# A change to a kernel

A Trainium2 kernel in Tile. Each change is traced through the code before it is run; then its result is given, and at the end why.

## The inputs

The reference program's inputs, by name, type and shape:

~~~text
x: float32 [32, 100, 128]
ctx_1024: float32 [32, 1444, 128]
mask_Bx1xSxS2_ik1: int32 [32, 1, 100, 1444]
mask_BxSxS2_ik1: int32 [32, 100, 1444]
mask_B_ik0: int32 [32]
g_xattn: float32 [4]
g_ffn: float32 [4]
L0_xattn_Wq: float32 [128, 128]
L0_xattn_bq: float32 [128]
L0_xattn_Wk: float32 [128, 128]
L0_xattn_bk: float32 [128]
L0_xattn_Wv: float32 [128, 128]
L0_xattn_bv: float32 [128]
L0_xattn_Wo: float32 [128, 128]
L0_xattn_bo: float32 [128]
L0_ffn_router_w: float32 [8, 128]
L0_ffn_rg: float32 [8, 128, 512]
L0_ffn_ru: float32 [8, 128, 512]
L0_ffn_rd: float32 [8, 512, 128]
L0_ffn_sg: float32 [128, 1024]
L0_ffn_su: float32 [128, 1024]
L0_ffn_sd: float32 [1024, 128]
L1_xattn_W_v: float32 [8, 8]
L1_xattn_W_o: float32 [128, 128]
L1_ffn_gw: float32 [128, 32]
L1_ffn_gb: float32 [32]
L1_ffn_w1: float32 [32, 128, 64]
L1_ffn_b1: float32 [32, 64]
L1_ffn_w3: float32 [32, 128, 64]
L1_ffn_b3: float32 [32, 64]
L1_ffn_w2: float32 [32, 64, 128]
L1_ffn_b2: float32 [32, 128]
L1_ffn_sw1: float32 [128, 128]
L1_ffn_sb1: float32 [128]
L1_ffn_sw3: float32 [128, 128]
L1_ffn_sb3: float32 [128]
L1_ffn_sw2: float32 [128, 128]
L1_ffn_sb2: float32 [128]
L2_xattn_Wq: float32 [128, 128]
L2_xattn_bq: float32 [128]
L2_xattn_Wk: float32 [128, 128]
L2_xattn_bk: float32 [128]
L2_xattn_Wv: float32 [128, 128]
L2_xattn_bv: float32 [128]
L2_xattn_ln_gamma: float32 [128]
L2_xattn_ln_beta: float32 [128]
L2_ffn_router_w: float32 [8, 128]
L2_ffn_gate_w: float32 [8, 352, 128]
L2_ffn_up_w: float32 [8, 352, 128]
L2_ffn_down_w: float32 [8, 128, 352]
L3_xattn_Wq: float32 [128, 128]
L3_xattn_Wk: float32 [128, 128]
L3_xattn_Wv: float32 [128, 128]
L3_xattn_Wo: float32 [128, 128]
L3_ffn_W_r: float32 [128, 128]
L3_ffn_W_k: float32 [128, 128]
L3_ffn_W_v: float32 [128, 128]
L3_ffn_mu_r: float32 [128]
L3_ffn_mu_k: float32 [128]
~~~

## The kernel

This version passes the check below. Parts that the changes do not touch are left out, as marked.

~~~python
from contextlib import ExitStack
import concourse.bass as bass
import concourse.tile as tile
from concourse import mybir
# ... lines 5 to 10 stand in the diff
PSUM = bass.MemoryType.PSUM
P = 128
B, S, D = 32, 100, 128
S2 = 1444
NQ = 4
QTR = S2 // NQ
# ... lines 17 to 23 stand in the diff
LN_EPS = 1e-5
F32_EPS = 1.1920928955078125e-07
NEG = -3.0e38
# ... lines 27 to 40 stand in the diff
    def __init__(self, tc, ctx, ins, out):
        self.tc, self.nc, self.ins, self.out = tc, tc.nc, ins, out
        nc = self.nc
        keep = ctx.enter_context(tc.tile_pool(name="keep", bufs=1))
        self.stat = ctx.enter_context(tc.tile_pool(name="stat", bufs=2))
        self.small = ctx.enter_context(tc.tile_pool(name="small", bufs=4))
        self.x = keep.tile([S, B, D], F32, name="x")
        nc.sync.dma_start(self.x, ins["x"].rearrange("b s d -> s b d"))
        self.cst = keep.tile([P, NCONST], F32, name="cst")
        nc.sync.dma_start(self.cst, ins["cst"])
        self.cols = keep.tile([P, NCOLS], F32, name="cols")
        nc.sync.dma_start(self.cols, ins["cols"])
        self.rows = keep.tile([P, NROWS], F32, name="rows")
        nc.sync.dma_start(self.rows, ins["rows"].partition_broadcast(P))
        lens = keep.tile([P, B], I32, name="lens")
        nc.sync.dma_start(lens, ins["lens"].partition_broadcast(P))
        self.lens = keep.tile([P, B], F32, name="lens_f")
        nc.vector.tensor_copy(self.lens, lens)
        self.tg = keep.tile([P, 8], F32, name="tg")
        nc.scalar.activation(self.tg, self.row("g_xattn", 8), AF.Tanh)
        self.ones = keep.tile([S, S], F32, name="ones")
        nc.vector.memset(self.ones, 1.0)
        self.mv = keep.tile([S, B, 2], F32, name="mv")
        self.ident = self.const("ident")
        for b in range(B):
            self.moments(b)
    def col(self, name, i=0):
        o, _ = COLS[name]
        return self.cols[:, o + i : o + i + 1]
    def row(self, name, n=None, p=P):
        o, w = ROWS[name]
        return self.rows[:p, o : o + (n or w)]
    def const(self, name, p=P):
        o, w = CONSTS[name]
        return self.cst[:p, o : o + w]
    def gate_x(self, layer):
        return self.tg[:S, layer : layer + 1]
    def gate_f(self, layer):
        return self.tg[:S, 4 + layer : 5 + layer]
    def load(self, pool, name, shape, src=None):
        t = pool.tile(shape, F32, name=f"w_{name}")
        self.nc.gpsimd.dma_start(t, self.ins[name] if src is None else src)
        return t
    def moments(self, b):
        st = self.small.tile([S, 6], F32, name="bnst")
        self.nc.vector.bn_stats(st, self.x[:, b, :])
        self.nc.vector.bn_aggr(self.mv[:, b, :], st)
    def inv_sqrt(self, var, eps, tag, scale=1.0):
        nc = self.nc
        v = self.stat.tile([S, B], F32, name=f"{tag}_v")
        nc.vector.tensor_scalar(v, var, scale, eps, ALU.mult, ALU.add)
        nc.scalar.activation(v, v, AF.Sqrt)
        r = self.stat.tile([S, B], F32, name=f"{tag}_r")
        nc.vector.reciprocal(r, v)
        return r
    def normed(self, b, rstd):
        xn = self.small.tile([S, D], F32, name="xn")
        self.nc.vector.tensor_scalar(
# ... lines 99 to 105 stand in the diff
            once, two, sp, ptp = pool("one", 1), pool("two", 2), pool("s", 8), pool("pt", 4)
            ps_s, ps_t = pool("pss", 4, space=PSUM), pool("pst", 2, space=PSUM)
            ps_v, ps_m = pool("psv", 1, space=PSUM), pool("psm", 1, space=PSUM)
            rstd = self.inv_sqrt(self.mv[:, :, 1], LN_EPS, "ln")
            gate = self.gate_x(layer)
# ... lines 111 to 148 stand in the diff
                xt = two.tile([P, S], F32, name="xt")
# ... lines 150 to 184 stand in the diff
                        nc.tensor.matmul(
                            pv[: KT[t], t - t0, :], ct[:, t * P : t * P + KT[t]], w["v"],
                            start=True, stop=True,
                        )
                    full = 4 if KT[t0 + 3] == P else 3
                    parts = [(P, t0, t0 + full)]
# ... lines 191 to 311 stand in the diff
                    evacuate(ex[:, :full, :], pt[:, :full, :])
                    if full < 4:
                        evacuate(ex[: KT[-1], 3, :], pt[: KT[-1], 3, :])
                    for t in range(t0, t0 + 4):
                        nc.tensor.matmul(
                            po, ex[: KT[t], t - t0, :], st["v"][: KT[t], t, :],
                            start=(t == 0), stop=(t == NT - 1),
                        )
                    yield
                dn = self.small.tile([S, 1], F32, name="dn1")
                nc.vector.scalar_tensor_tensor(
                    dn, st["neg"], 1e38, st["den"], ALU.is_lt, ALU.mult
                )
# ... lines 325 to 347 stand in the diff
        for b in range(B):
            st = self.small.tile([S, 6], F32, name="bnst")
            nc.vector.bn_stats(st, cx[:, b, :])
            nc.vector.bn_aggr(mv[:, b, :], st)
        rstd = self.inv_sqrt(mv[:, :, 1], LN_EPS, "cln")
        for b0 in range(0, B, GB):
            t = pool.tile([S, GB, D], F32, name="cn")
            for b in range(b0, b0 + GB):
                nc.vector.tensor_scalar(
                    t[:, b - b0, :], cx[:, b, :], mv[:, b, 0:1], rstd[:, b : b + 1], ALU.subtract, ALU.mult
                )
            spread = lambda r: r.unsqueeze(1).to_broadcast([S, GB, D])
            nc.gpsimd.tensor_tensor(t, t, spread(self.row("gamma", p=S)), ALU.mult)
            nc.gpsimd.tensor_tensor(t, t, spread(self.row("beta", p=S)), ALU.add)
            xs = self.x[:, b0 : b0 + GB, :]
            nc.vector.scalar_tensor_tensor(xs, t, gate, xs, ALU.mult, ALU.add)
            for b in range(b0, b0 + GB):
                self.moments(b)
    def ffn_pools(self, layer, es):
        pool = lambda n, k, **kw: es.enter_context(
            self.tc.tile_pool(name=f"f{layer}_{n}", bufs=k, **kw)
        )
        self.f1, self.f2, self.f3 = pool("one", 1), pool("two", 2), pool("three", 3)
        self.pg, self.pu = pool("pg", 2, space=PSUM), pool("pu", 2, space=PSUM)
        self.po, self.pm = pool("po", 2, space=PSUM), pool("pm", 2, space=PSUM)
    def misc(self):
        return self.pm.tile([P, 512], F32, name="misc", tag="m")
    def normed_t(self, squares=None):
        nc = self.nc
        rstd = self.inv_sqrt(self.mv[:, :, 1], LN_EPS, "ln")
        xt = self.f1.tile([P, B * S], F32, name="xt")
        for g in range(NG):
            ps = self.misc()
            for i in range(GB):
                b = g * GB + i
                xn = self.normed(b, rstd)
                nc.tensor.transpose(ps[:, i * S : (i + 1) * S], xn, self.ident[:S, :S])
                if squares is not None:
                    sq = self.small.tile([S, D], F32, name="sq")
# ... lines 387 to 389 left out
    def router(self, xt, wr, n):
# ... lines 391 to 393 left out
        for b0 in range(0, B, nb):
            ps = self.misc()
# ... lines 396 to 402 left out
    def spread(self, t, g, n):
# ... lines 404 to 416 left out
    def top_k(self, pool, s, g, n, k, tag):
# ... lines 418 to 421 left out
        for i in range(k):
# ... lines 423 to 432 left out
            if i < k - 1:
                flat = lambda t: t.rearrange("p g n -> p (g n)")
# ... lines 435 to 446 left out
        ps = self.misc()
# ... lines 448 to 451 left out
    def add_back(self, layer, g, ot, last=False):
        nc = self.nc
        ps = self.misc()
# ... lines 455 to 468 left out
        todo = None
# ... lines 470 to 494 left out
    def ffn0(self, w):
        nc = self.nc
        E, K, CAP = 8, 2, int(1.25 * B * S / 8)
# ... lines 498 to 513 left out
            cnt = self.f1.tile([S, B * E], F32, name="cnt")
# ... lines 515 to 555 left out
    def ffn1(self, w):
        nc = self.nc
        E, K, G, KG = 32, 4, 8, 4
        N = E // G
        with ExitStack() as es:
# ... lines 561 to 563 left out
            with self.tc.tile_pool(name="f1_route", bufs=1) as rp:
# ... lines 565 to 581 left out
            for g in range(NG):
                cols = slice(g * GT, (g + 1) * GT)
# ... lines 584 to 600 left out
    def ffn2(self, w):
        nc = self.nc
        E, CH = 8, [(0, 128), (128, 128), (256, 96)]
        with ExitStack() as es:
            self.ffn_pools(2, es)
            xt = self.normed_t()
            lg = self.router(xt, w["r"], E)
            wt = self.weights_t(self.top_k(self.f1, lg, B, E, 1, "t2"), E)
            for g in range(NG):
                xg = xt[:, g * GT : (g + 1) * GT]
                own = {}
                def unit(e, i, g=g, xg=xg, own=own):
# ... lines 613 to 617 left out
                    at, n = CH[i]
# ... lines 619 to 626 left out
    def ffn3(self, w):
        nc = self.nc
        with ExitStack() as es:
            self.ffn_pools(3, es)
            xt = self.normed_t()
            rest = self.f1.tile([P, 2], F32, name="rest")
            o = COLS["mu_r"][0]
            nc.vector.tensor_scalar(rest, self.cols[:, o : o + 2], -1.0, 1.0, ALU.mult, ALU.add)
            for g in range(NG):
# ... lines 636 to 638 left out
                for i, mu in enumerate(("mu_r", "mu_k")):
                    m = self.f2.tile([P, GB, S], F32, name=mu)
                    nc.gpsimd.memset(m[:, :, 0:1], 0.0)
                    nc.vector.tensor_scalar(
                        m[:, :, 1:], x3[:, :, : S - 1], rest[:, i : i + 1], None, ALU.mult
                    )
                    mf = m.rearrange("p b t -> p (b t)")
                    nc.vector.scalar_tensor_tensor(mf, xg, self.col(mu), mf, ALU.mult, ALU.add)
# ... lines 647 to 655 left out
                nc.vector.tensor_tensor(ka, ka, ka, ALU.mult)
                v = self.po.tile([P, GT], F32, name="out")
                nc.tensor.matmul(v, w["v"], ka, start=True, stop=True)
                ot = self.f2.tile([P, GT], F32, name="ot")
                nc.vector.tensor_tensor(ot, rs, v, ALU.mult)
                self.add_back(3, g, ot, last=True)
@with_exitstack
def tile_gated_cross_attention_stack(ctx: ExitStack, tc: tile.TileContext, ins: dict, out: bass.AP):
    m = Model(tc, ctx, ins, out)
    def weights(layer, attention, ffn):
# ... lines 666 to 673 stand in the diff
            "sel8": ("sel8", [8, 8, P], None),
            "sg": ("F0_sg", [P, 1024], None),
            "su": ("F0_su", [P, 1024], None),
            "sd": ("F0_sd", [P, 8, P], ins["F0_sd"].rearrange("(c p) h -> p c h", p=P)),
            "rg": ("F0_rg", [P, 8, 512], ins["F0_rg"].rearrange("e d i -> d e i")),
# ... lines 679 to 689 stand in the diff
            "w3": ("F1_w3", [P, 2048], None),
            "w2": ("F1_w2", [P, 16, P], None),
            "b2": ("F1_b2", [32, P], None),
            "sw1": ("F1_sw1", sq, None),
# ... lines 694 to 700 stand in the diff
            "r": ("F2_r", [P, 8], None),
            "sel8": ("sel8", [8, 8, P], None),
            "gate": ("F2_gate", [P, 8, 352], None),
# ... lines 704 to 724 stand in the diff
            o[h * DK : (h + 1) * DK, h * DK : (h + 1) * DK] = w.T
        return o
    a = {
        "x": i["x"],
        "ctxT": i["ctx_1024"].transpose(0, 2, 1),
        "mask1": i["mask_Bx1xSxS2_ik1"],
        "mask2": i["mask_BxSxS2_ik1"],
        "lens": i["mask_B_ik0"],
    }
# ... lines 734 to 751 stand in the diff
    a["F1_gw"] = i["L1_ffn_gw"]
    a["F1_w1"] = i["L1_ffn_w1"].transpose(1, 0, 2).reshape(D, 2048)
    a["F1_w3"] = i["L1_ffn_w3"].transpose(1, 0, 2).reshape(D, 2048)
    a["F1_w2"] = i["L1_ffn_w2"].reshape(16, P, D).transpose(1, 0, 2)
    a["F1_b2"] = i["L1_ffn_b2"]
    for n in ("sw1", "sw3", "sw2"):
        a[f"F1_{n}"] = i[f"L1_ffn_{n}"]
    a["F2_r"] = i["L2_ffn_router_w"].T
    a["F2_gate"] = i["L2_ffn_gate_w"].transpose(2, 0, 1)
    a["F2_up"] = i["L2_ffn_up_w"].transpose(2, 0, 1)
    down = np.zeros((8, 384, D), i["L2_ffn_down_w"].dtype)
    down[:, :352] = i["L2_ffn_down_w"].transpose(0, 2, 1)
    a["F2_down"] = down.reshape(8, 3, P, D).transpose(2, 0, 1, 3)
    for n in "rkv":
        a[f"F3_{n}"] = i[f"L3_ffn_W_{n}"].T
    cst = np.zeros((P, NCONST), np.float32)
    cst[:, 0:128] = np.eye(P)
    cst[:, 128:132] = (np.arange(P)[:, None] % 32) // DK == np.arange(NSET)
    cst[:S, 132:232] = np.triu(np.ones((S, S)))
    cst[:, 232:264] = np.arange(32, 0, -1)
    a["cst"] = cst
    a["sel8"] = np.repeat(np.eye(8, dtype=np.float32)[:, :, None], P, 2)
    a["sel32"] = np.repeat(np.eye(32, dtype=np.float32), 64, 1).reshape(32, 16, P)
    return {k: np.ascontiguousarray(v) for k, v in a.items()}
def kernel(**inputs):
# ... lines 777 to 780 left out
    ins = {
# ... lines 782 to 789 left out
~~~

## The check

Each version is built for the chip and then run in the instruction-level simulator with its race detector on. The run must end, and the outputs must be finite and agree with the reference within bounds. A version can fail by a data race, a semaphore race, a deadlock, NaN or inf, wrong values, a read of memory that it has not written, or a refusal by the build. The simulator fills memory that was never written with NaN and refuses most reads of bytes that still belong to an earlier tile. Tile gives a tile its slot at its first write; tiles of one tag take their slots in the order in which the code first writes them, while other ready work may be reordered; a deadlock over slots is found when the kernel is built.

## Change 1, to the kernel above

~~~diff
--- before.py
+++ after.py
@@ -5,6 +5,7 @@
 from concourse._compat import with_exitstack
 F32 = mybir.dt.float32
 I32 = mybir.dt.int32
+BF16 = mybir.dt.bfloat16
 AF = mybir.ActivationFunctionType
 ALU = mybir.AluOpType
 AX = mybir.AxisListType
@@ -17,7 +18,10 @@
 NT = -(-S2 // P)
 KT = [min(P, S2 - t * P) for t in range(NT)]
 NSET, NCG, DK = 4, 4, 8
-VPAD = D + 32 - DK
+VC = 32 + DK
+VW = NCG * VC + DK
+NCH = 3
+CH = [0, 482, 964, S2]
 GB = 4
 NG = B // GB
 GT = GB * S
@@ -27,14 +31,14 @@
 COLS = {
     "L0_bq": (0, 1), "L0_bk": (1, 1), "L2_bq": (2, 1), "L2_bk": (3, 1),
     "L1_sb1": (4, 1), "L1_sb3": (5, 1), "L1_sb2": (6, 1), "mu_r": (7, 1), "mu_k": (8, 1),
-    "L1_b1": (9, 16), "L1_b3": (25, 16),
+    "L1_b1": (9, 16), "L1_b3": (25, 16), "L0_bv": (41, 1),
 }
-NCOLS = 41
+NCOLS = 42
 ROWS = {
-    "L0_bv": (0, 128), "L0_bo": (128, 128), "L2_bv": (256, 128), "gamma": (384, 128),
-    "beta": (512, 128), "L1_gb": (640, 32), "g_xattn": (672, 4), "g_ffn": (676, 4),
+    "L0_bo": (0, 128), "L2_bv": (128, 128), "gamma": (256, 128), "beta": (384, 128), "L1_gb": (512, 32),
+    "g_xattn": (544, 4), "g_ffn": (548, 4),
 }
-NROWS = 680
+NROWS = 552
 CONSTS = {"ident": (0, 128), "qmask": (128, 4), "tri": (132, 100), "rev": (232, 32)}
 NCONST = 264
 class Model:
@@ -99,7 +103,314 @@
             xn, self.x[:, b, :], self.mv[:, b, 0:1], rstd[:, b : b + 1], ALU.subtract, ALU.mult
         )
         return xn
-    def attention(self, layer, w, scale, bq=None, bk=None, bv=None, bo=None, one_head=False):
+    def heads_attention(self, layer, w, scale, bq=None, bk=None, bv=None, bo=None):
+        nc, tc = self.nc, self.tc
+        E = mybir.EngineType
+        with ExitStack() as es:
+            pool = lambda n, k, **kw: es.enter_context(tc.tile_pool(name=f"a{layer}_{n}", bufs=k, **kw))
+            once, two, three, xp = pool("one", 1), pool("two", 2), pool("three", 3), pool("ex", 3)
+            ps, pvp = pool("ps", 7, space=PSUM), pool("pv", 1, space=PSUM)
+            bank = lambda n, dt=F32: ps.tile([P, 512 if dt == F32 else 1024], dt, name=n, tag="s")
+            rstd = self.inv_sqrt(self.mv[:, :, 1], LN_EPS, "ln")
+            gate = self.gate_x(layer)
+            qm = once.tile([P, NSET, S], F32, name="qm")
+            nc.vector.tensor_scalar(
+                qm, self.const("qmask").unsqueeze(2).to_broadcast([P, NSET, S]), scale, None, ALU.mult
+            )
+            oneb = once.tile([P, P], BF16, name="oneb")
+            nc.vector.memset(oneb, 1.0)
+            idb = once.tile([P, P], BF16, name="idb")
+            nc.vector.tensor_copy(idb, self.ident)
+            vts = [once.tile([P, NT, VW], F32, name=f"v{i}") for i in range(2)]
+            for v in vts:
+                nc.gpsimd.memset(v, 1.0)
+            mxs = [once.tile([S, NSET, P], BF16, name=f"mexp{i}") for i in range(2)]
+            for m in mxs:
+                nc.gpsimd.memset(m, 0.0)
+            if layer == 3:
+                iota = once.tile([P, S2], F32, name="iota")
+                nc.gpsimd.iota(
+                    iota, [[1, S2]], base=0, channel_multiplier=0, allow_small_or_imprecise_dtypes=True
+                )
+                key = once.tile([P, NT], F32, name="key")
+                nc.gpsimd.iota(
+                    key, [[P, NT]], base=0, channel_multiplier=1, allow_small_or_imprecise_dtypes=True
+                )
+            st = [{} for _ in range(B)]
+            def load(b):
+                t = st[b]
+                t["ct"] = three.tile([P, S2], F32, name="ct")
+                nc.sync.dma_start(t["ct"], self.ins["ctxT"][b])
+                t["ck"] = t["ct"]
+                if layer == 1:
+                    t["mi"] = two.tile([S, S2], I32, name="mi")
+                    nc.sync.dma_start(t["mi"], self.ins["mask1"][b, 0])
+                    t["mti"] = two.tile([P, NT * S], I32, name="mti")
+                    nc.sync.dma_start(t["mti"], self.ins["mask1T"][b])
+            def masks(b):
+                t = st[b]
+                if layer == 1:
+                    t["mask"] = two.tile([S, S2], F32, name="mask")
+                    t["cnt"] = self.small.tile([S, 1], F32, name="cnt")
+                    nc.vector.tensor_scalar(
+                        t["mask"], t["mi"], 0.0, 0.0, ALU.not_equal, ALU.add, accum_out=t["cnt"]
+                    )
+                    t["off"] = two.tile([P, NT * S], F32, name="off")
+                    nc.gpsimd.tensor_scalar(t["off"], t["mti"], 0.0, None, ALU.is_equal)
+                if layer == 3:
+                    ln = self.lens[:, b : b + 1]
+                    t["mask"] = two.tile([S, S2], F32, name="mask")
+                    nc.gpsimd.tensor_scalar(t["mask"], iota[:S], ln[:S], -1e6, ALU.is_ge, ALU.mult)
+                    t["ck"] = two.tile([P, S2], F32, name="ck")
+                    nc.gpsimd.tensor_scalar(t["ck"], iota, ln, None, ALU.is_lt)
+                    nc.gpsimd.tensor_tensor(t["ck"], t["ck"], t["ct"], ALU.mult)
+            def masks_by_key(b):
+                t = st[b]
+                if layer == 1:
+                    t["add"] = two.tile([P, NT * S], BF16, name="madd")
+                    nc.gpsimd.tensor_scalar(t["add"], t["off"], NEG, None, ALU.mult)
+                if layer == 3:
+                    t["kb"] = two.tile([P, NT], F32, name="kb")
+                    nc.gpsimd.tensor_scalar(t["kb"], key, self.lens[:, b : b + 1], -1e6, ALU.is_ge, ALU.mult)
+            def norm(b):
+                st[b]["xn"] = self.normed(b, rstd)
+            def q_in(b):
+                px = bank("px")
+                nc.tensor.transpose(px[:, :S], st[b]["xn"], self.ident[:S, :S])
+                st[b]["xt"] = two.tile([P, S], F32, name="xt")
+                nc.scalar.copy(st[b]["xt"], px[:, :S])
+            def q_out(b):
+                pq = bank("pq")
+                nc.tensor.matmul(pq[:, :S], w["q"], st[b]["xt"], start=True, stop=True)
+                st[b]["q"] = three.tile([P, NSET, S], F32, name="q")
+                spread = pq[:, :S].unsqueeze(1).to_broadcast([P, NSET, S])
+                if bq is None:
+                    nc.vector.tensor_tensor(st[b]["q"], spread, qm, ALU.mult)
+                else:
+                    nc.vector.scalar_tensor_tensor(st[b]["q"], spread, bq, qm, ALU.add, ALU.mult)
+            def k_part(b, i):
+                if i == 0:
+                    st[b]["k"] = three.tile([P, S2], F32, name="k")
+                at = slice(i * QTR, (i + 1) * QTR)
+                pk = bank("pk")
+                nc.tensor.matmul(pk[:, :QTR], w["k"], st[b]["ck"][:, at], start=True, stop=True)
+                if bk is None:
+                    nc.scalar.copy(st[b]["k"][:, at], pk[:, :QTR])
+                else:
+                    nc.scalar.activation(st[b]["k"][:, at], pk[:, :QTR], AF.Identity, bias=bk)
+            def v_part(b, i):
+                v = st[b]["v"] = vts[b % 2]
+                t0 = 4 * i
+                pv = bank("pv")
+                for t in range(t0, t0 + 4):
+                    nc.tensor.matmul(
+                        pv[: KT[t], (t - t0) * D : (t - t0 + 1) * D],
+                        st[b]["ct"][:, t * P : t * P + KT[t]], w["v"], start=True, stop=True,
+                    )
+                full = 4 if KT[t0 + 3] == P else 3
+                for kp, a, z in [(P, t0, t0 + full)] + ([(KT[-1], NT - 1, NT)] if full < 4 else []):
+                    dst = v[:kp, a:z, : NCG * VC].rearrange("p t (c e) -> p t c e", e=VC)[:, :, :, DK:]
+                    src = pv[:kp, (a - t0) * D : (z - t0) * D]
+                    nc.scalar.copy(dst, src.rearrange("p (t c e) -> p t c e", c=NCG, e=32))
+            def scores_max(b, j):
+                s, i = divmod(j, NCH)
+                t = st[b]
+                if j == 0:
+                    t["mx"] = two.tile([S, NSET * NCG, NCH], F32, name="mx")
+                a, z = CH[i], CH[i + 1]
+                pps = [bank("psc") for _ in range(NCG)]
+                for c in range(NCG):
+                    r = slice(32 * c, 32 * c + 32)
+                    nc.tensor.matmul(
+                        pps[c][:S, : z - a], t["q"][r, s, :], t["k"][r, a:z], start=True, stop=True
+                    )
+                for c in range(NCG):
+                    mx = t["mx"][:, s * NCG + c, i : i + 1]
+                    src = pps[c][:S, : z - a]
+                    if layer == 0:
+                        nc.vector.tensor_reduce(mx, src, AX.X, ALU.max)
+                    else:
+                        junk = two.tile([S, CH[1]], F32, name="junk")
+                        nc.vector.tensor_tensor_reduce(
+                            junk[:, : z - a], src, t["mask"][:, a:z], 1.0, -3.4e38,
+                            ALU.mult if layer == 1 else ALU.add, ALU.max, mx,
+                        )
+            def maxima(b):
+                t = st[b]
+                neg = t["neg"] = three.tile([S, NSET * NCG], F32, name="neg")
+                nc.vector.tensor_reduce(neg, t["mx"], AX.X, ALU.max, negate=True)
+                me = mxs[b % 2].rearrange("p s (c e) -> p s c e", e=32)
+                rest = neg.rearrange("p (s c) -> p s c", c=NCG)
+                for i in range(3):
+                    nc.gpsimd.tensor_copy(me[:, :, :, i], rest)
+                    if i < 2:
+                        less = self.small.tile([S, NSET, NCG], F32, name="less")
+                        nc.gpsimd.tensor_tensor(less, rest, me[:, :, :, i], ALU.subtract)
+                        rest = less
+            def maxima_t(b):
+                pm = bank("pm", BF16)
+                for s in range(NSET):
+                    nc.tensor.transpose(pm[:, s * S : (s + 1) * S], mxs[b % 2][:, s, :], idb[:S, :S])
+                st[b]["max"] = two.tile([P, NSET * S], BF16, name="maxt")
+                nc.scalar.copy(st[b]["max"], pm[:, : NSET * S])
+            def scores_exp(b, t):
+                s_, kp = st[b], KT[t]
+                pps = [bank("pse") for _ in range(NCG)]
+                for c in range(NCG):
+                    r = slice(32 * c, 32 * c + 32)
+                    nc.tensor.matmul(
+                        pps[c][:kp, : NSET * S], s_["k"][r, t * P : t * P + kp],
+                        s_["q"][r].rearrange("p s q -> p (s q)"), start=True, stop=False,
+                    )
+                for c in range(NCG):
+                    r = slice(32 * c, 32 * c + 32)
+                    nc.tensor.matmul(
+                        pps[c][:kp, : NSET * S], oneb[r, :kp], s_["max"][r], start=False, stop=layer != 1
+                    )
+                if layer == 1:
+                    for c in range(NCG):
+                        nc.tensor.matmul(
+                            pps[c][:kp, : NSET * S].rearrange("p (s q) -> p s q", s=NSET), idb[:kp, :kp],
+                            s_["add"][:kp, t * S : (t + 1) * S].unsqueeze(1).to_broadcast([kp, NSET, S]),
+                            start=False, stop=True,
+                        )
+                ex = s_["ex", t] = xp.tile([P, NCG, NSET * S], F32, name="ex")
+                for c in range(NCG):
+                    if layer == 3:
+                        nc.scalar.activation(
+                            ex[:kp, c], pps[c][:kp, : NSET * S], AF.Exp, bias=s_["kb"][:kp, t : t + 1]
+                        )
+                    else:
+                        nc.scalar.activation(ex[:kp, c], pps[c][:kp, : NSET * S], AF.Exp)
+            def values(b, t):
+                s_, kp = st[b], KT[t]
+                if t == 0:
+                    s_["out"] = pvp.tile([P, 512], F32, name="pav")
+                ex = s_.pop(("ex", t))
+                for c in range(NCG):
+                    o = VC * c
+                    nc.tensor.matmul(
+                        s_["out"][32 * c : 32 * c + 32, S : NSET * S], s_["v"][:kp, t, o + 16 : o + 48],
+                        ex[:kp, c, S:], start=t == 0, stop=t == NT - 1, skip_group_check=True,
+                    )
+                for c in range(NCG):
+                    o = VC * c
+                    nc.tensor.matmul(
+                        s_["out"][32 * c : 32 * c + 32, :S], s_["v"][:kp, t, o : o + 32],
+                        ex[:kp, c, :S], start=False, stop=t == NT - 1, skip_group_check=True,
+                    )
+            def off_values(b, i):
+                t = st[b]
+                if i == 0:
+                    t["po"] = bank("poff")
+                for k in range(4 * i, 4 * i + 4):
+                    nc.tensor.matmul(
+                        t["po"][:S, :D].rearrange("p (c e) -> p c e", e=32), t["off"][: KT[k], k * S : (k + 1) * S],
+                        t["v"][: KT[k], k, : NCG * VC].rearrange("p (c e) -> p c e", e=VC)[:, :, DK:],
+                        start=k == 0, stop=k == NT - 1,
+                    )
+                if i == 2:
+                    t["offv"] = two.tile([S, D], F32, name="offv")
+                    nc.scalar.copy(t["offv"], t["po"][:S, :D])
+                    t["noff"] = self.small.tile([S, 1], F32, name="noff")
+                    nc.vector.tensor_scalar(t["noff"], t["cnt"], -1.0, float(S2), ALU.mult, ALU.add)
+                    t["woff"] = two.tile([S, NSET * NCG], F32, name="woff")
+                    nc.vector.tensor_scalar(t["woff"], t["neg"], 0.0, None, ALU.min)
+                    nc.scalar.activation(t["woff"], t["woff"], AF.Exp)
+            def end_copy(b):
+                st[b]["oc"] = two.tile([P, NSET * S], F32, name="oc")
+                nc.scalar.copy(st[b]["oc"], st[b]["out"][:, : NSET * S])
+            def end_turn(b):
+                t = st[b]
+                pt = bank("pt")
+                for i, s in enumerate((1, 2, 3, 0)):
+                    nc.tensor.transpose(
+                        pt[:S, i * P : (i + 1) * P], t["oc"][:, s * S : (s + 1) * S], self.ident
+                    )
+                rd = self.small.tile([S, NSET, NCG], F32, name="rd")
+                o = t["o"] = two.tile([S, D], F32, name="o")
+                o4 = o.rearrange("p (c s e) -> p s c e", c=NCG, s=NSET)
+                sums = pt[:S, :384].rearrange("p (s c e) -> p s c e", s=3, e=32)[:, :, :, 24]
+                sum0 = pt[:S, 384:].rearrange("p (c e) -> p c e", e=32)
+                parts = pt[:S, :408].rearrange("p (s e) -> p s e", e=136)[:, :, :P].rearrange(
+                    "p s (c e) -> p s c e", e=32)[:, :, :, :DK]
+                if layer == 1:
+                    wo = t["woff"].rearrange("p (s c) -> p s c", c=NCG)
+                    d = self.small.tile([S, NSET, NCG], F32, name="dsum")
+                    nc.vector.scalar_tensor_tensor(d[:, 1:], wo[:, 1:], t["noff"], sums, ALU.mult, ALU.add)
+                    nc.vector.scalar_tensor_tensor(d[:, 0], wo[:, 0], t["noff"], sum0[:, :, 0], ALU.mult, ALU.add)
+                    nc.vector.reciprocal(rd, d)
+                    f = two.tile([S, D], F32, name="of")
+                    f4 = f.rearrange("p (c s e) -> p s c e", c=NCG, s=NSET)
+                    v4 = t["offv"].rearrange("p (c s e) -> p s c e", c=NCG, s=NSET)
+                    nc.vector.tensor_tensor(f4, v4, wo.unsqueeze(3).to_broadcast([S, NSET, NCG, DK]), ALU.mult)
+                    nc.vector.tensor_tensor(f4[:, 1:], f4[:, 1:], parts, ALU.add)
+                    nc.vector.tensor_tensor(f4[:, 0], f4[:, 0], sum0[:, :, DK : 2 * DK], ALU.add)
+                    nc.vector.tensor_tensor(o4, f4, rd.unsqueeze(3).to_broadcast([S, NSET, NCG, DK]), ALU.mult)
+                else:
+                    nc.vector.reciprocal(rd[:, 1:], sums)
+                    nc.vector.reciprocal(rd[:, 0], sum0[:, :, 0])
+                    nc.vector.tensor_tensor(
+                        o4[:, 1:], parts, rd[:, 1:].unsqueeze(3).to_broadcast([S, 3, NCG, DK]), ALU.mult
+                    )
+                    nc.vector.tensor_tensor(
+                        o4[:, 0], sum0[:, :, DK : 2 * DK], rd[:, 0].unsqueeze(2).to_broadcast([S, NCG, DK]), ALU.mult
+                    )
+            def end_back(b):
+                pa = bank("pa")
+                nc.tensor.transpose(pa[:, :S], st[b]["o"], self.ident[:S, :S])
+                at = st[b]["at"] = two.tile([P, S], F32, name="at")
+                if bv is None:
+                    nc.scalar.copy(at, pa[:, :S])
+                else:
+                    nc.scalar.activation(at, pa[:, :S], AF.Identity, bias=bv)
+            def end_out(b):
+                po = bank("po")
+                nc.tensor.matmul(po[:S, :D], st[b]["at"], w["o"], start=True, stop=True)
+                add = po[:S, :D]
+                if bo is not None:
+                    add = self.small.tile([S, D], F32, name="pob")
+                    nc.vector.tensor_tensor(add, po[:S, :D], bo[:S], ALU.add)
+                nc.vector.scalar_tensor_tensor(
+                    self.x[:, b, :], add, gate, self.x[:, b, :], ALU.mult, ALU.add
+                )
+                self.moments(b)
+                st[b] = None
+            plan = [(-14, load), (-11, masks), (-8, norm), (NT - 2, masks_by_key)]
+            tail = [(-7, q_in), (-6, q_out)]
+            tail += [(i - 5, lambda b, i=i: k_part(b, i)) for i in range(NQ)]
+            tail += [(2 + 3 * i, lambda b, i=i: v_part(b, i)) for i in range(3)]
+            tail += [(NT + 1, maxima_t)]
+            if layer == 1:
+                tail += [(NT - 2 + i, lambda b, i=i: off_values(b, i)) for i in range(3)]
+            lag = NT + 2
+            end = lag + NT
+            tail += [(end + 1, end_turn), (end + 2, end_back), (end + 3, end_out)]
+            with tc.manual_schedule(engines={E.PE, E.DVE, E.Activation, E.Pool, E.SP}):
+                for g in range(-14, NT * (B - 1) + end + 4):
+                    def at(step):
+                        b, r = divmod(g - step, NT)
+                        return b if r == 0 and 0 <= b < B else None
+                    for step, f in plan:
+                        if (b := at(step)) is not None:
+                            f(b)
+                    b, t = divmod(g - lag, NT)
+                    if 0 <= b < B:
+                        scores_exp(b, t)
+                    b, j = divmod(g, NT)
+                    if 0 <= b < B:
+                        scores_max(b, j)
+                        if j == NT - 1:
+                            maxima(b)
+                    b, t = divmod(g - lag - 1, NT)
+                    if 0 <= b < B:
+                        values(b, t)
+                        if t == NT - 1:
+                            end_copy(b)
+                    for step, f in tail:
+                        if (b := at(step)) is not None:
+                            f(b)
+    def attention(self, layer, w, scale, bq, bk, bv):
         nc, tc = self.nc, self.tc
         with ExitStack() as es:
             pool = lambda n, k, **kw: es.enter_context(tc.tile_pool(name=f"a{layer}_{n}", bufs=k, **kw))
@@ -111,38 +422,19 @@
             rot = [0]
             def evacuate(dst, src):
                 rot[0] = (rot[0] + 1) % 7
-                if layer == 1 or rot[0] < 4:
+                if rot[0] < 4:
                     nc.scalar.copy(dst, src)
                 else:
                     nc.vector.tensor_copy(dst, src)
-            if one_head:
-                cx = once.tile([S, B, D], F32, name="cx")
-            else:
-                qm = once.tile([P, NSET], F32, name="qm")
-                nc.vector.tensor_scalar(qm, self.const("qmask"), scale, None, ALU.mult)
-            if layer == 3:
-                iota = once.tile([P, S2], F32, name="iota")
-                nc.gpsimd.iota(
-                    iota, [[1, S2]], base=0, channel_multiplier=0, allow_small_or_imprecise_dtypes=True
-                )
+            cx = once.tile([S, B, D], F32, name="cx")
             def prologue(b):
                 ct = two.tile([P, S2], F32, name="ct")
                 nc.sync.dma_start(ct, self.ins["ctxT"][b])
                 st = {}
-                if layer in (1, 2):
-                    mi = two.tile([S, S2], I32, name="mi")
-                    src = self.ins["mask1"][b, 0] if layer == 1 else self.ins["mask2"][b]
-                    nc.sync.dma_start(mi, src)
-                    st["mask"] = two.tile([S, S2], F32, name="mask")
-                    if layer == 1:
-                        nc.vector.tensor_scalar(st["mask"], mi, 0, None, ALU.not_equal)
-                    else:
-                        nc.vector.tensor_scalar(st["mask"], mi, 0, NEG, ALU.is_equal, ALU.mult)
-                if layer == 3:
-                    st["mask"] = two.tile([S, S2], F32, name="mask")
-                    nc.vector.tensor_scalar(
-                        st["mask"], iota[:S], self.lens[:S, b : b + 1], -1e6, ALU.is_ge, ALU.mult
-                    )
+                mi = two.tile([S, S2], I32, name="mi")
+                nc.sync.dma_start(mi, self.ins["mask2"][b])
+                st["mask"] = two.tile([S, S2], F32, name="mask")
+                nc.vector.tensor_scalar(st["mask"], mi, 0, NEG, ALU.is_equal, ALU.mult)
                 xn = self.normed(b, rstd)
                 px = ps_m.tile([P, S], F32, name="px", tag="m")
                 nc.tensor.transpose(px, xn, self.ident[:S, :S])
@@ -150,35 +442,15 @@
                 nc.scalar.copy(xt, px)
                 pq = ps_m.tile([P, S], F32, name="pq", tag="m")
                 nc.tensor.matmul(pq, w["q"], xt, start=True, stop=True)
-                if one_head:
-                    st["q"] = two.tile([P, S], F32, name="q")
-                    nc.vector.tensor_scalar(st["q"], pq, bq, scale, ALU.add, ALU.mult)
-                else:
-                    st["q"] = two.tile([P, NSET, S], F32, name="q")
-                    for s in range(NSET):
-                        m = qm[:, s : s + 1]
-                        if bq is None:
-                            nc.vector.tensor_scalar(st["q"][:, s, :], pq, m, None, ALU.mult)
-                        else:
-                            nc.vector.tensor_scalar(st["q"][:, s, :], pq, bq, m, ALU.add, ALU.mult)
+                st["q"] = two.tile([P, S], F32, name="q")
+                nc.vector.tensor_scalar(st["q"], pq, bq, scale, ALU.add, ALU.mult)
                 st["k"] = two.tile([P, S2], F32, name="k")
                 for i in range(NQ):
                     at = slice(i * QTR, (i + 1) * QTR)
                     pk = ps_s.tile([P, QTR], F32, name="pk", tag="s")
                     nc.tensor.matmul(pk, w["k"], ct[:, at], start=True, stop=True)
-                    kd = st["k"][:, at]
-                    if layer == 3:
-                        nc.vector.scalar_tensor_tensor(
-                            kd, iota[:, at], self.lens[:, b : b + 1], pk, ALU.is_lt, ALU.mult
-                        )
-                    elif bk is None:
-                        nc.scalar.copy(kd, pk)
-                    else:
-                        nc.scalar.activation(kd, pk, AF.Identity, bias=bk)
-                width = D if one_head else VPAD
-                st["v"] = two.tile([P, NT, width], F32, name="v")
-                if not one_head:
-                    nc.gpsimd.memset(st["v"][:, :, D:], 0.0)
+                    nc.scalar.activation(st["k"][:, at], pk, AF.Identity, bias=bk)
+                st["v"] = two.tile([P, NT, D], F32, name="v")
                 for t0 in range(0, NT, 4):
                     pv = ps_s.tile([P, 4, D], F32, name="pv", tag="s")
                     for t in range(t0, t0 + 4):
@@ -191,121 +463,33 @@
                     if full < 4:
                         parts.append((KT[-1], NT - 1, NT))
                     for kp, a, z in parts:
-                        dst, src = st["v"][:kp, a:z, :D], pv[:kp, a - t0 : z - t0, :]
-                        if bv is None:
-                            nc.scalar.copy(dst, src)
-                        else:
-                            nc.vector.tensor_tensor(
-                                dst, src, bv[:kp].unsqueeze(1).to_broadcast([kp, z - a, D]), ALU.add
-                            )
+                        nc.vector.tensor_tensor(
+                            st["v"][:kp, a:z, :], pv[:kp, a - t0 : z - t0, :],
+                            bv[:kp].unsqueeze(1).to_broadcast([kp, z - a, D]), ALU.add,
+                        )
                 return st
-            def masked(st, dst, src, i, mx):
-                mask = st["mask"][:, i * QTR : (i + 1) * QTR] if layer else None
-                if layer == 0:
-                    nc.vector.tensor_scalar(dst, src, 1.0, None, ALU.mult, ALU.max, accum_out=mx)
-                elif layer == 1:
-                    nc.vector.scalar_tensor_tensor(dst, src, 1e-20 * scale, mask, ALU.add, ALU.mult)
-                else:
-                    nc.vector.tensor_tensor_reduce(dst, src, mask, 1.0, -3.4e38, ALU.add, ALU.max, mx)
-            def phase_a(st, s):
-                if s == 0:
-                    st["den"] = two.tile([S, NSET * NCG], F32, name="den")
-                nm = 1 if layer == 1 else NQ
-                mx = self.small.tile([S, NCG, nm], F32, name="mx")
-                scs = st["sc"] = [sp.tile([S, S2], F32, name="sc") for _ in range(NCG)]
-                for i in range(NQ):
-                    at = slice(i * QTR, (i + 1) * QTR)
-                    pps = [ps_s.tile([S, QTR], F32, name="psc", tag="s") for _ in range(NCG)]
-                    for c in range(NCG):
-                        r = slice(32 * c, 32 * c + 32)
-                        nc.tensor.matmul(pps[c], st["q"][r, s, :], st["k"][r, at], start=True, stop=True)
-                    for c in range(NCG):
-                        masked(st, scs[c][:, at], pps[c], i, mx[:, c, i : i + 1] if nm > 1 else None)
-                    yield
-                if layer == 1:
-                    for c in range(NCG):
-                        nc.vector.tensor_reduce(mx[:, c, :], scs[c], AX.X, ALU.max)
-                neg = self.small.tile([S, NCG], F32, name="neg")
-                nc.vector.tensor_reduce(neg, mx, AX.X, ALU.max, negate=True)
-                for c in range(NCG):
-                    i = s * NCG + c
-                    nc.scalar.activation(
-                        scs[c], scs[c], AF.Exp, bias=neg[:, c : c + 1], accum_out=st["den"][:, i : i + 1]
-                    )
-            def phase_b(b, st, s, scs):
-                if s == 0:
-                    st["pv"] = ps_v.tile([P, NSET, S], F32, name="pav")
-                def values(t, ex):
-                    for c in range(NCG):
-                        h8 = DK * (4 * c + s)
-                        nc.tensor.matmul(
-                            st["pv"][32 * c : 32 * c + 32, s, :],
-                            st["v"][: KT[t], t, h8 : h8 + 32],
-                            ex[: KT[t], c, :],
-                            start=(t == 0),
-                            stop=(t == NT - 1),
-                        )
-                todo = None
-                for t in range(NT):
-                    kp = KT[t]
-                    pt = ps_t.tile([P, NCG, S], F32, name="ptp", tag="t")
-                    for c in range(NCG):
-                        nc.tensor.transpose(pt[:kp, c, :], scs[c][:, t * P : t * P + kp], self.ident[:S, :S])
-                    ex = ptp.tile([P, NCG, S], F32, name="ex")
-                    evacuate(ex[:kp], pt[:kp])
-                    if todo is not None:
-                        values(*todo)
-                    todo = (t, ex)
-                    if t % 3 == 2:
-                        yield
-                values(*todo)
-                if s == NSET - 1:
-                    project(b, st)
-            def project(b, st):
-                rd = self.small.tile([S, NSET * NCG], F32, name="rd")
-                nc.vector.reciprocal(rd, st["den"])
-                re = two.tile([S, NSET * NCG, 32], F32, name="re")
-                nc.vector.tensor_copy(re, rd.unsqueeze(2).to_broadcast([S, NSET * NCG, 32]))
-                ref = re.rearrange("p a c -> p (a c)")
-                pt = ps_t.tile([P, NSET, S], F32, name="ptn", tag="t")
-                for k in range(NSET):
-                    nc.tensor.transpose(pt[:, k, :], ref[:, k * P : (k + 1) * P], self.ident[:S, :S])
-                rn = two.tile([P, NSET, S], F32, name="rn")
-                nc.scalar.copy(rn, pt)
-                at = two.tile([P, NSET, S], F32, name="at")
-                nc.vector.tensor_tensor(at, st["pv"], rn, ALU.mult)
-                po = ps_m.tile([S, D], F32, name="po", tag="m")
-                for k in range(NSET):
-                    nc.tensor.matmul(po, at[:, k, :], w["o"][:, k, :], start=(k == 0), stop=(k == NSET - 1))
-                add = po
-                if bo is not None:
-                    add = self.small.tile([S, D], F32, name="pob")
-                    nc.vector.tensor_tensor(add, po, bo[:S], ALU.add)
-                nc.vector.scalar_tensor_tensor(
-                    self.x[:, b, :], add, gate, self.x[:, b, :], ALU.mult, ALU.add
-                )
-                self.moments(b)
-            def one_a(st, s):
+            def scores(st):
                 st["den"] = two.tile([S, 1], F32, name="den")
                 mx = self.small.tile([S, NQ], F32, name="mx1")
-                sc = sp.tile([S, S2], F32, name="sc")
-                st["sc"] = [sc]
+                sc = st["sc"] = sp.tile([S, S2], F32, name="sc")
                 for i in range(NQ):
                     at = slice(i * QTR, (i + 1) * QTR)
                     pp = ps_s.tile([S, QTR], F32, name="psc", tag="s")
                     nc.tensor.matmul(pp, st["q"], st["k"][:, at], start=True, stop=True)
-                    masked(st, sc[:, at], pp, i, mx[:, i : i + 1])
+                    nc.vector.tensor_tensor_reduce(
+                        sc[:, at], pp, st["mask"][:, at], 1.0, -3.4e38, ALU.add, ALU.max, mx[:, i : i + 1]
+                    )
                     yield
                 st["neg"] = self.small.tile([S, 1], F32, name="neg1")
                 nc.vector.tensor_reduce(st["neg"], mx, AX.X, ALU.max, negate=True)
                 nc.scalar.activation(sc, sc, AF.Exp, bias=st["neg"], accum_out=st["den"])
-            def one_b(b, st, s, scs):
+            def values(b, st):
                 po = ps_v.tile([S, D], F32, name="poc")
                 for t0 in range(0, NT, 4):
                     pt = ps_t.tile([P, 4, S], F32, name="ptp", tag="t")
                     for t in range(t0, t0 + 4):
                         nc.tensor.transpose(
-                            pt[: KT[t], t - t0, :], scs[0][:, t * P : t * P + KT[t]], self.ident[:S, :S]
+                            pt[: KT[t], t - t0, :], st["sc"][:, t * P : t * P + KT[t]], self.ident[:S, :S]
                         )
                     ex = ptp.tile([P, 4, S], F32, name="ex")
                     full = 4 if KT[t0 + 3] == P else 3
@@ -325,23 +509,19 @@
                 rd = self.small.tile([S, 1], F32, name="rd1")
                 nc.vector.reciprocal(rd, dn)
                 nc.vector.tensor_scalar(cx[:, b, :], po, rd, None, ALU.mult)
-            nset = 1 if one_head else NSET
-            run_a, run_b = (one_a, one_b) if one_head else (phase_a, phase_b)
             state = {0: prologue(0)}
             behind = iter(())
             for b in range(B):
-                for s in range(nset):
-                    if s == nset - 1 and b + 1 < B:
-                        state[b + 1] = prologue(b + 1)
-                    for _ in run_a(state[b], s):
-                        next(behind, None)
-                    for _ in behind:
-                        pass
-                    behind = run_b(b, state[b], s, state[b]["sc"])
+                if b + 1 < B:
+                    state[b + 1] = prologue(b + 1)
+                for _ in scores(state[b]):
+                    next(behind, None)
+                for _ in behind:
+                    pass
+                behind = values(b, state[b])
             for _ in behind:
                 pass
-            if one_head:
-                self.context_norm(cx, gate, two)
+            self.context_norm(cx, gate, two)
     def context_norm(self, cx, gate, pool):
         nc = self.nc
         mv = pool.tile([S, B, 2], F32, name="cmv")
@@ -666,8 +846,8 @@
         wp = ctx2.enter_context(tc.tile_pool(name=f"w{layer}", bufs=1))
         att = {k: m.load(wp, f"A{layer}_{k}", s) for k, s in attention.items()}
         return att, {k: m.load(wp, n, s, src) for k, (n, s, src) in ffn.items()}
-    sq, so = [P, P], [P, NSET, D]
-    heads = {"q": sq, "k": sq, "v": sq, "o": so}
+    sq = [P, P]
+    heads = {"q": sq, "k": sq, "v": sq, "o": sq}
     with ExitStack() as ctx2:
         a, f = weights(0, heads, {
             "r": ("F0_r", [P, 8], None),
@@ -679,11 +859,11 @@
             "ru": ("F0_ru", [P, 8, 512], ins["F0_ru"].rearrange("e d i -> d e i")),
             "rd": ("F0_rd", [P, 8, 4, P], ins["F0_rd"].rearrange("e (c p) h -> p e c h", p=P)),
         })
-        m.attention(0, a, DK ** -0.5, bq=m.col("L0_bq"), bk=m.col("L0_bk"), bv=m.row("L0_bv"),
-                    bo=m.row("L0_bo"))
+        m.heads_attention(0, a, DK ** -0.5, bq=m.col("L0_bq"), bk=m.col("L0_bk"), bv=m.col("L0_bv"),
+                          bo=m.row("L0_bo"))
         m.ffn0(f)
     with ExitStack() as ctx2:
-        a, f = weights(1, {"q": sq, "o": so}, {
+        a, f = weights(1, {"q": sq, "o": sq}, {
             "gw": ("F1_gw", [P, 32], None),
             "sel32": ("sel32", [32, 16, P], None),
             "w1": ("F1_w1", [P, 2048], None),
@@ -694,7 +874,7 @@
             "sw3": ("F1_sw3", sq, None),
             "sw2": ("F1_sw2", sq, None),
         })
-        m.attention(1, {**a, "k": a["q"], "v": a["q"]}, D ** -0.5)
+        m.heads_attention(1, {**a, "k": a["q"], "v": a["q"]}, D ** -0.5)
         m.ffn1(f)
     with ExitStack() as ctx2:
         a, f = weights(2, {"q": sq, "k": sq, "v": sq}, {
@@ -704,21 +884,16 @@
             "up": ("F2_up", [P, 8, 352], None),
             "down": ("F2_down", [P, 8, 3, P], None),
         })
-        m.attention(2, a, D ** -0.5, bq=m.col("L2_bq"), bk=m.col("L2_bk"), bv=m.row("L2_bv"),
-                    one_head=True)
+        m.attention(2, a, D ** -0.5, bq=m.col("L2_bq"), bk=m.col("L2_bk"), bv=m.row("L2_bv"))
         m.ffn2(f)
     with ExitStack() as ctx2:
         a, f = weights(3, heads, {k: (f"F3_{k}", sq, None) for k in "rkv"})
-        m.attention(3, a, DK ** -0.5)
+        m.heads_attention(3, a, DK ** -0.5)
         m.ffn3(f)
 def layout(i):
     import numpy as np
     i = {k: np.asarray(v) for k, v in i.items()}
     flat = lambda *names: np.concatenate([i[n].reshape(-1) for n in names])
-    def out_rows(wo):
-        w = np.zeros((NCG, 32, NSET, D), wo.dtype)
-        w[:, :DK] = wo.reshape(NCG, NSET, DK, D).transpose(0, 2, 1, 3)
-        return w.reshape(P, NSET, D)
     def blocks(w):
         o = np.zeros((D, D), w.dtype)
         for h in range(D // DK):
@@ -734,18 +909,21 @@
     cols = [i[n].reshape(1, -1) for n in (
         "L0_xattn_bq", "L0_xattn_bk", "L2_xattn_bq", "L2_xattn_bk", "L1_ffn_sb1", "L1_ffn_sb3", "L1_ffn_sb2",
         "L3_ffn_mu_r", "L3_ffn_mu_k")]
-    cols += [i["L1_ffn_b1"].reshape(16, P), i["L1_ffn_b3"].reshape(16, P)]
+    cols += [i["L1_ffn_b1"].reshape(16, P), i["L1_ffn_b3"].reshape(16, P), i["L0_xattn_bv"].reshape(1, P)]
+    by_key = np.zeros((B, NT * P, S), i["mask_Bx1xSxS2_ik1"].dtype)
+    by_key[:, :S2] = a["mask1"][:, 0].transpose(0, 2, 1)
+    a["mask1T"] = by_key.reshape(B, NT, P, S).transpose(0, 2, 1, 3).reshape(B, P, NT * S)
     a["cols"] = np.concatenate(cols).T
-    a["rows"] = flat("L0_xattn_bv", "L0_xattn_bo", "L2_xattn_bv", "L2_xattn_ln_gamma", "L2_xattn_ln_beta",
+    a["rows"] = flat("L0_xattn_bo", "L2_xattn_bv", "L2_xattn_ln_gamma", "L2_xattn_ln_beta",
                      "L1_ffn_gb", "g_xattn", "g_ffn")
     for n in "qkv":
         a[f"A0_{n}"] = i[f"L0_xattn_W{n}"].T
         a[f"A2_{n}"] = i[f"L2_xattn_W{n}"]
         a[f"A3_{n}"] = i[f"L3_xattn_W{n}"]
     a["A1_q"] = blocks(i["L1_xattn_W_v"])
-    a["A0_o"] = out_rows(i["L0_xattn_Wo"].T)
-    a["A1_o"] = out_rows(i["L1_xattn_W_o"].T)
-    a["A3_o"] = out_rows(i["L3_xattn_Wo"])
+    a["A0_o"] = i["L0_xattn_Wo"].T
+    a["A1_o"] = i["L1_xattn_W_o"].T
+    a["A3_o"] = i["L3_xattn_Wo"]
     a["F0_r"] = i["L0_ffn_router_w"].T
     for n in ("sg", "su", "sd", "rg", "ru", "rd"):
         a[f"F0_{n}"] = i[f"L0_ffn_{n}"]
~~~

### Trace

1. Hunks in order.
- `BF16`, `VC = 40`, `VW = 168`, `CH`; `L0_bv` moves from `ROWS` to `COLS` (42 columns, 552 row values).
- New `heads_attention`: PSUM pools `ps` (7 slots, tag "s") and `pv` (1 slot); SBUF `vts`, `mxs` (bf16), `ct`, `k`, `q`, `ex`; a 12-step pipeline under `manual_schedule`.
- `attention` is cut to the one-head path of layer 2.
- `o` weights become [128,128]; the layout gains `mask1T`.

2. Do the layout offsets agree? `rows`: bo 0, L2_bv 128, gamma 256, beta 384, gb 512, g_xattn 544, g_ffn 548, total 552. `cols`: 9+16+16+1 = 42, with bv at 41. NT = ceil(1444/128) = 12, KT[-1] = 36, and NSET*NCH = 12 = NT. CH widths are 482, 482, 480, each within 512. All match. The line that builds `ins` and the dtype of `mask1T` is left out.

3. PSUM size: 7 + 1 = 8 banks; `bank("pm", BF16)` is 1024×2 = 2 KiB. It fits exactly.

4. Can the seven slots deadlock? In step g, `scores_exp` takes four `pse`, released by four Exp on ScalarE. `scores_max` then takes four `psc`: three free slots, plus one released by the Exp issued just before, which needs only work issued earlier: PE matmuls and, in layer 3, `kb`. At g+1 `pse` waits on the VectorE reduces of g, issued earlier. Tail banks are read in the call that writes them.

5. `poff` in layer 1 is the exception: written at step 10, read at step 12, so six slots rotate in steps 11 and 12. At most four are taken before their readers are issued, so five are needed. If slots were given in strict turn, the seventh tile after `poff` would wait on it while its remaining matmuls stand later on PE. The tail order at step 10 is `k_part(b+1, 3)` (step −2+12), then `poff`; step 11 asks for eight more. Tile gives a slot at first write and a freed slot serves, so a `pse` slot released by Exp covers it.

6. SBUF lifetimes in steps, period 12.
- `ct` (3 slots): −14 to 8. `k`, `q` (3): −6 to 25, 31 < 36.
- `mi`, `mti`: −14 to −11. `mask` (2): −11 to 11; batch b+2 writes at 13.
- `off` (2): −11 to 12; b+2 writes at 13, one step clear.
- `madd`, `kb` (2): 10 to 25. `maxt`: 13 to 25. `neg`: 11 to 12. `woff`, `offv`: 12 to 27. `cnt`, `noff` have 4 slots.
- `pav` (1): `values(b,0)` at 15, `end_copy` at 26, next batch at 27.
- `vts[b%2]`: written 2, 5, 8, read to 26. Batch b+2 writes tiles 0–3 at b's step 26, in `tail`, after `values(b, 11)` of that step; tiles 8–11 come at 32.
No writer precedes the release it needs.

7. Unwritten reads? `vts` are set to 1.0 and `mxs` to 0.0 whole. `pv[:36, 384:512]` is read only on 36 partitions (`full = 3` at t0 = 8). `mx` gets all 16×3 columns by j = 11. `junk` is never read.

8. Row tiles: four K=32 matmuls start at partitions 0/32/64/96, each into its own `pps[c]`. In layer 1 a full-array `idb` matmul follows the row-tiled one into the same bank; the Trainium skill (TensorE) says matmuls start and end in program order. Its warning on row tiles concerns two row tiles of one tiling mode; within one `pps` set these never share a bank here, and a slot is taken again only after its release.

9. `values` and the written bits. At t = 0 the first loop has `start=True` on partitions 32c..32c+31, columns 100–399. The second loop has `start=False` on columns 0–99. The Trainium skill (PSUM) says a first matmul clears the bits of the whole bank on the quadrants it writes, so columns 0–99 are overwritten, not added to. Each c has its own quadrant. From t = 1 both add. `end_copy` reads columns 0–399, all written.

10. V layout. Block c spans 40c..40c+39: 8 ones, then 32 values; 160–167 are ones. Slice `o+16:o+48` holds value columns 8–31, then 8 ones; for c = 3 it ends at 168 = VW. Rows 0–7 are set 1, 8–15 set 2, 16–23 set 3, 24–31 sums. Slice `o:o+32` holds sums in rows 0–7 and set 0 in rows 8–15.

11. `end_turn`: blocks i = 0..2 hold s = 1..3. `parts` with stride 136 starts at 128i + 8i + 32c, which is row 8i of block i: the right set. The highest index is 272+96+7 = 375. `sums` reads row 24; `sum0` from 384 reads row 0 and rows 8–15. `o` is ordered (c s e), column 32c+8s+e, the plain head order that the unpadded `w["o"]` expects. Adding `bv` after the softmax is exact because weights sum to 1.

12. The maximum: `neg` is split into three bf16 parts in columns 32c+0..2, transposed, and summed by `oneb[r]`. `q` columns (s q) match `max` columns s*S+q. The bf16 transpose writes 100 elements at byte 200s: even count, 4-byte aligned, as the PSUM rule needs. The shift cancels in the ratio. An fp32 matmul and a bf16 matmul share one group into fp32 PSUM; on such a mix the Trainium skill does not say more than that accumulation is fp32.

13. Layer 1 values. Old scores were (s+1e-20·scale)·mask, so masked keys weigh exp(0−max). The new max is over s·mask; masked keys get −3e38 (finite in bf16, whose range exceeds it) and exp gives 0. They return through `woff·offv` and `woff·noff`, with `noff` = 1444 − cnt. If a key is masked, max ≥ 0 and `min(neg,0)` changes nothing. `cnt` is the `accum_out` with `ALU.add`; the passing code used op1 as the reducing op, so `mask` stays 0/1, and adding 0.0 would be harmless anyway. The dropped 1e-20 is negligible.

14. Layer 3 values. `ck` zeroes masked columns, so k is 0 there, as before. `key` = 128t+p. With len > 0, exp(0−max−1e6) = 0. With len = 0, max = −1e6, neg = 1e6; bf16 parts 999424 + 576 are exact, and the bias −1e6 gives exp(0) = 1, uniform over the unmasked `ct` values, as before.

15. Operands. All GpSimd operands are in SBUF; DMAs keep their dtype; VectorE instructions take one PSUM input each. `o4`, `f4`, `parts` have three free dims. GpSimd chains stay on the same partitions, and Tile inserts the waits. SBUF in layer 1: ct 17.3, k 17.3, vts 16.1, mi, mask 23.1, mti, off 19.2, madd 4.8, ex, q 9.6, junk 3.9 KB, about 120 KB with the rest. The removed `sc` pool alone was 46 KB, so layer 0 shrinks.

16. No fault follows from the printed lines. The riskiest new access is the `start=False` write to columns 0–99 of `pav` at t = 0, closed by the `start=t == 0` loop issued just before on the same bank and quadrants. Remaining risk lies in a builder refusal of a new operand form or the held `poff` slot. The forecast is a pass.

Verdict before the run: it passes the check (chance of passing: 62 in 100).

### Result

The version passed the check. It also gave the right result on a Trainium2 chip.

## Why change 1 passed

A near version read memory that it had not written, or went out of bounds:

~~~text
RuntimeError: Attempt to read data for psum tensor pav_564 (id: 90) accessed memory that's partially uninitialized
~~~

From that version to this one:

~~~diff
--- before.py
+++ after.py
@@ -297,5 +297,5 @@
                     o = VC * c
                     nc.tensor.matmul(
-                        s_["out"][32 * c : 32 * c + 16, :S], s_["v"][:kp, t, o : o + 16],
+                        s_["out"][32 * c : 32 * c + 32, :S], s_["v"][:kp, t, o : o + 32],
                         ex[:kp, c, :S], start=False, stop=t == NT - 1, skip_group_check=True,
                     )
~~~

The tightest place is `end_copy`: `nc.scalar.copy(st[b]["oc"], st[b]["out"][:, : NSET * S])` reads all 128 partitions of columns 0–399 of `pav`. The first loop of `values` writes columns 100–399 on every partition. Columns 0–99 come only from the second loop, and `s_["out"][32 * c : 32 * c + 32, :S]` with `o : o + 32` fills 32 partitions for each of the four c.

The near version wrote `32 * c : 32 * c + 16`, which covers the rows that `end_turn` uses through `sum0` (row 0 and rows 8–15). That left 64 partitions × 100 columns of `pav_564` unwritten. The message names the tensor but not the reader; in the printed code only this copy reads `pav`.

The deciding rule comes from the message: an engine copy's read must lie wholly in written memory, even where the values are dropped later. The Trainium skill (PSUM) differs for the chip: a first matmul clears bits, not data, and unwritten bytes stay readable with old contents. The near version on a chip: not run.

That page also makes `start=False` safe at t = 0. The `start=t == 0` loop clears the bank's bits on each quadrant, so columns 0–99 are overwritten rather than added to.

The trace in hindsight. Step 9 decided it with "all written", though it did not count the second loop's 32 partitions per c.

Step 15 is false at "ex, q 9.6": `ex` is 3 × 6400 B and `q` 3 × 1600 B, 24.0 KB together. The listed tiles alone make 125.7 KB, above "about 120 KB with the rest". Step 6 gives `k` "−6 to 25"; `k` is first written at −5.

"DMAs keep their dtype" in step 15 rested on left-out lines, as step 2 had said of `mask1T`; the offsets in step 2 stand in printed lines. Step 5 guessed that any freed slot serves; step 13 leaned on the passing code for `accum_out`. The result settles the held `poff` slot, the space, the new operand forms and the mixed fp32/bf16 group.

To carry over. When several matmuls fill one PSUM tile in pieces and one copy evacuates it whole, lay the partitions and columns of every write against the copy's range, rows that are discarded later included. A `start=True` matmul clears written bits over its bank and quadrants but writes only its own output.
